# Zero-fill of the batch-0 weight staging buffer ahead of the raw weight loads on the Vector engine

A Trainium2 kernel in raw Bass, reviewed for correctness before it was run.

## The reference

~~~python
import numpy as np
import jax
import jax.numpy as jnp
def _softmax(x, axis=-1):
    return jax.nn.softmax(x, axis=axis)
def _gelu(x):
    return jax.nn.gelu(x, approximate=True)
def _silu(x):
    return jax.nn.silu(x)
def _sigmoid(x):
    return jax.nn.sigmoid(x)
def _layernorm(x, axis=-1, eps=1e-05):
    m = jnp.mean(x, axis=axis, keepdims=True)
    v = jnp.var(x, axis=axis, keepdims=True)
    return (x - m) / jnp.sqrt(v + eps)
def _scatter_add(tgt, idx, src, axis=0):
    return tgt.at[idx].add(src)
def _segment_sum(src, seg, n):
    return jax.ops.segment_sum(src, seg, n)
kernel_name = 'mk_dlrm_tower_d1_rec_r8_f53d0b'
def setup_inputs(seed: int=0):
    np.random.seed(seed)
    _w = jnp.asarray
    def _rec_inputs():
        import jax
        import jax.numpy as jnp
        _tk = jax.random.key(seed)
        dense_ctx = jax.random.normal(jax.random.fold_in(_tk, 190), (2048, 16), jnp.float32)
        ids = jnp.stack([jax.random.randint(jax.random.fold_in(_tk, 200 + f), (2048,), 0, v, jnp.int32) for f, v in enumerate([12500, 1000, 12500, 12500, 1250, 1250, 12500, 1250, 12500, 1000, 12500, 125000, 125000, 125000, 1000, 1250, 1250, 1250, 1250, 1000, 125000, 125000, 12500, 125000, 1000, 12500, 1000, 1250, 12500, 1000, 12500, 1000, 1000, 12500, 12500, 1000, 1250, 12500, 1250, 1000])], axis=1)
        tbl_0 = 0.05 * jax.random.normal(jax.random.fold_in(_tk, 500 + 0), (12500, 32), jnp.float32)
        tbl_1 = 0.05 * jax.random.normal(jax.random.fold_in(_tk, 500 + 1), (1000, 32), jnp.float32)
        tbl_2 = 0.05 * jax.random.normal(jax.random.fold_in(_tk, 500 + 2), (12500, 32), jnp.float32)
        tbl_3 = 0.05 * jax.random.normal(jax.random.fold_in(_tk, 500 + 3), (12500, 32), jnp.float32)
        tbl_4 = 0.05 * jax.random.normal(jax.random.fold_in(_tk, 500 + 4), (1250, 32), jnp.float32)
        tbl_5 = 0.05 * jax.random.normal(jax.random.fold_in(_tk, 500 + 5), (1250, 32), jnp.float32)
        tbl_6 = 0.05 * jax.random.normal(jax.random.fold_in(_tk, 500 + 6), (12500, 32), jnp.float32)
        tbl_7 = 0.05 * jax.random.normal(jax.random.fold_in(_tk, 500 + 7), (1250, 32), jnp.float32)
        tbl_8 = 0.05 * jax.random.normal(jax.random.fold_in(_tk, 500 + 8), (12500, 32), jnp.float32)
        tbl_9 = 0.05 * jax.random.normal(jax.random.fold_in(_tk, 500 + 9), (1000, 32), jnp.float32)
        tbl_10 = 0.05 * jax.random.normal(jax.random.fold_in(_tk, 500 + 10), (12500, 32), jnp.float32)
        tbl_11 = 0.05 * jax.random.normal(jax.random.fold_in(_tk, 500 + 11), (125000, 32), jnp.float32)
        tbl_12 = 0.05 * jax.random.normal(jax.random.fold_in(_tk, 500 + 12), (125000, 32), jnp.float32)
        tbl_13 = 0.05 * jax.random.normal(jax.random.fold_in(_tk, 500 + 13), (125000, 32), jnp.float32)
        tbl_14 = 0.05 * jax.random.normal(jax.random.fold_in(_tk, 500 + 14), (1000, 32), jnp.float32)
        tbl_15 = 0.05 * jax.random.normal(jax.random.fold_in(_tk, 500 + 15), (1250, 32), jnp.float32)
        tbl_16 = 0.05 * jax.random.normal(jax.random.fold_in(_tk, 500 + 16), (1250, 32), jnp.float32)
        tbl_17 = 0.05 * jax.random.normal(jax.random.fold_in(_tk, 500 + 17), (1250, 32), jnp.float32)
        tbl_18 = 0.05 * jax.random.normal(jax.random.fold_in(_tk, 500 + 18), (1250, 32), jnp.float32)
        tbl_19 = 0.05 * jax.random.normal(jax.random.fold_in(_tk, 500 + 19), (1000, 32), jnp.float32)
        tbl_20 = 0.05 * jax.random.normal(jax.random.fold_in(_tk, 500 + 20), (125000, 32), jnp.float32)
        tbl_21 = 0.05 * jax.random.normal(jax.random.fold_in(_tk, 500 + 21), (125000, 32), jnp.float32)
        tbl_22 = 0.05 * jax.random.normal(jax.random.fold_in(_tk, 500 + 22), (12500, 32), jnp.float32)
        tbl_23 = 0.05 * jax.random.normal(jax.random.fold_in(_tk, 500 + 23), (125000, 32), jnp.float32)
        tbl_24 = 0.05 * jax.random.normal(jax.random.fold_in(_tk, 500 + 24), (1000, 32), jnp.float32)
        tbl_25 = 0.05 * jax.random.normal(jax.random.fold_in(_tk, 500 + 25), (12500, 32), jnp.float32)
        tbl_26 = 0.05 * jax.random.normal(jax.random.fold_in(_tk, 500 + 26), (1000, 32), jnp.float32)
        tbl_27 = 0.05 * jax.random.normal(jax.random.fold_in(_tk, 500 + 27), (1250, 32), jnp.float32)
        tbl_28 = 0.05 * jax.random.normal(jax.random.fold_in(_tk, 500 + 28), (12500, 32), jnp.float32)
        tbl_29 = 0.05 * jax.random.normal(jax.random.fold_in(_tk, 500 + 29), (1000, 32), jnp.float32)
        tbl_30 = 0.05 * jax.random.normal(jax.random.fold_in(_tk, 500 + 30), (12500, 32), jnp.float32)
        tbl_31 = 0.05 * jax.random.normal(jax.random.fold_in(_tk, 500 + 31), (1000, 32), jnp.float32)
        tbl_32 = 0.05 * jax.random.normal(jax.random.fold_in(_tk, 500 + 32), (1000, 32), jnp.float32)
        tbl_33 = 0.05 * jax.random.normal(jax.random.fold_in(_tk, 500 + 33), (12500, 32), jnp.float32)
        tbl_34 = 0.05 * jax.random.normal(jax.random.fold_in(_tk, 500 + 34), (12500, 32), jnp.float32)
        tbl_35 = 0.05 * jax.random.normal(jax.random.fold_in(_tk, 500 + 35), (1000, 32), jnp.float32)
        tbl_36 = 0.05 * jax.random.normal(jax.random.fold_in(_tk, 500 + 36), (1250, 32), jnp.float32)
        tbl_37 = 0.05 * jax.random.normal(jax.random.fold_in(_tk, 500 + 37), (12500, 32), jnp.float32)
        tbl_38 = 0.05 * jax.random.normal(jax.random.fold_in(_tk, 500 + 38), (1250, 32), jnp.float32)
        tbl_39 = 0.05 * jax.random.normal(jax.random.fold_in(_tk, 500 + 39), (1000, 32), jnp.float32)
        _rk = jax.random.fold_in(_tk, 7)
        W_top1 = 0.0354441 * jax.random.normal(jax.random.fold_in(_tk, 801), (796, 512), jnp.float32)
        W_top2 = 0.0441942 * jax.random.normal(jax.random.fold_in(_tk, 802), (512, 256), jnp.float32)
        W_top3 = 0.0625 * jax.random.normal(jax.random.fold_in(_tk, 803), (256, 1), jnp.float32)
        b_top1 = jnp.zeros((512,), jnp.float32)
        b_top2 = jnp.zeros((256,), jnp.float32)
        return (dense_ctx, ids, tbl_0, tbl_1, tbl_2, tbl_3, tbl_4, tbl_5, tbl_6, tbl_7, tbl_8, tbl_9, tbl_10, tbl_11, tbl_12, tbl_13, tbl_14, tbl_15, tbl_16, tbl_17, tbl_18, tbl_19, tbl_20, tbl_21, tbl_22, tbl_23, tbl_24, tbl_25, tbl_26, tbl_27, tbl_28, tbl_29, tbl_30, tbl_31, tbl_32, tbl_33, tbl_34, tbl_35, tbl_36, tbl_37, tbl_38, tbl_39, W_top1, b_top1, W_top2, b_top2, W_top3)
    dense_ctx, ids, tbl_0, tbl_1, tbl_2, tbl_3, tbl_4, tbl_5, tbl_6, tbl_7, tbl_8, tbl_9, tbl_10, tbl_11, tbl_12, tbl_13, tbl_14, tbl_15, tbl_16, tbl_17, tbl_18, tbl_19, tbl_20, tbl_21, tbl_22, tbl_23, tbl_24, tbl_25, tbl_26, tbl_27, tbl_28, tbl_29, tbl_30, tbl_31, tbl_32, tbl_33, tbl_34, tbl_35, tbl_36, tbl_37, tbl_38, tbl_39, W_top1, b_top1, W_top2, b_top2, W_top3 = _rec_inputs()
    def _L0_rec_setup():
        import jax, jax.numpy as jnp
        import numpy as np
        NUM_FIELDS = 40
        _I_IDX, _J_IDX = np.triu_indices(NUM_FIELDS, k=1)
        key = jax.random.key(seed)
        k1, k2 = jax.random.split(key)
        batch, num_fields, embed_dim = (1024, NUM_FIELDS, 32)
        num_interactions = num_fields * (num_fields - 1) // 2
        embeddings = jax.random.normal(k1, (batch, num_fields, embed_dim), dtype=jnp.float32)
        W = jax.random.normal(k2, (num_interactions, embed_dim, embed_dim), dtype=jnp.float32)
        return {'embeddings': embeddings, 'W': W}
    _L0_rec_all = _L0_rec_setup()
    _L0_rec_in = {k: v for k, v in _L0_rec_all.items() if k in ('W',)}
    del _L0_rec_all
    return {'dense_ctx': dense_ctx, 'ids': ids, 'tbl_0': tbl_0, 'tbl_1': tbl_1, 'tbl_2': tbl_2, 'tbl_3': tbl_3, 'tbl_4': tbl_4, 'tbl_5': tbl_5, 'tbl_6': tbl_6, 'tbl_7': tbl_7, 'tbl_8': tbl_8, 'tbl_9': tbl_9, 'tbl_10': tbl_10, 'tbl_11': tbl_11, 'tbl_12': tbl_12, 'tbl_13': tbl_13, 'tbl_14': tbl_14, 'tbl_15': tbl_15, 'tbl_16': tbl_16, 'tbl_17': tbl_17, 'tbl_18': tbl_18, 'tbl_19': tbl_19, 'tbl_20': tbl_20, 'tbl_21': tbl_21, 'tbl_22': tbl_22, 'tbl_23': tbl_23, 'tbl_24': tbl_24, 'tbl_25': tbl_25, 'tbl_26': tbl_26, 'tbl_27': tbl_27, 'tbl_28': tbl_28, 'tbl_29': tbl_29, 'tbl_30': tbl_30, 'tbl_31': tbl_31, 'tbl_32': tbl_32, 'tbl_33': tbl_33, 'tbl_34': tbl_34, 'tbl_35': tbl_35, 'tbl_36': tbl_36, 'tbl_37': tbl_37, 'tbl_38': tbl_38, 'tbl_39': tbl_39, 'W_top1': W_top1, 'b_top1': b_top1, 'W_top2': W_top2, 'b_top2': b_top2, 'W_top3': W_top3, 'L0_rec_W': _L0_rec_in['W']}
def reference(dense_ctx, ids, tbl_0, tbl_1, tbl_2, tbl_3, tbl_4, tbl_5, tbl_6, tbl_7, tbl_8, tbl_9, tbl_10, tbl_11, tbl_12, tbl_13, tbl_14, tbl_15, tbl_16, tbl_17, tbl_18, tbl_19, tbl_20, tbl_21, tbl_22, tbl_23, tbl_24, tbl_25, tbl_26, tbl_27, tbl_28, tbl_29, tbl_30, tbl_31, tbl_32, tbl_33, tbl_34, tbl_35, tbl_36, tbl_37, tbl_38, tbl_39, W_top1, b_top1, W_top2, b_top2, W_top3, L0_rec_W):
    import jax
    import jax.numpy as jnp
    def _L0_rec_ref(embeddings, W):
        import jax, jax.numpy as jnp
        import numpy as np
        NUM_FIELDS = 40
        _I_IDX, _J_IDX = np.triu_indices(NUM_FIELDS, k=1)
        vi = embeddings[:, _I_IDX, :]
        vj = embeddings[:, _J_IDX, :]
        return jnp.einsum('bke,kef,bkf->bk', vi, W, vj)
    e = jnp.stack([tbl_0[ids[:, 0]], tbl_1[ids[:, 1]], tbl_2[ids[:, 2]], tbl_3[ids[:, 3]], tbl_4[ids[:, 4]], tbl_5[ids[:, 5]], tbl_6[ids[:, 6]], tbl_7[ids[:, 7]], tbl_8[ids[:, 8]], tbl_9[ids[:, 9]], tbl_10[ids[:, 10]], tbl_11[ids[:, 11]], tbl_12[ids[:, 12]], tbl_13[ids[:, 13]], tbl_14[ids[:, 14]], tbl_15[ids[:, 15]], tbl_16[ids[:, 16]], tbl_17[ids[:, 17]], tbl_18[ids[:, 18]], tbl_19[ids[:, 19]], tbl_20[ids[:, 20]], tbl_21[ids[:, 21]], tbl_22[ids[:, 22]], tbl_23[ids[:, 23]], tbl_24[ids[:, 24]], tbl_25[ids[:, 25]], tbl_26[ids[:, 26]], tbl_27[ids[:, 27]], tbl_28[ids[:, 28]], tbl_29[ids[:, 29]], tbl_30[ids[:, 30]], tbl_31[ids[:, 31]], tbl_32[ids[:, 32]], tbl_33[ids[:, 33]], tbl_34[ids[:, 34]], tbl_35[ids[:, 35]], tbl_36[ids[:, 36]], tbl_37[ids[:, 37]], tbl_38[ids[:, 38]], tbl_39[ids[:, 39]]], axis=1)
    z = _L0_rec_ref(e, L0_rec_W)
    z = z.reshape(z.shape[0], -1)
    h = jnp.concatenate([z, dense_ctx], axis=1)
    h = jnp.maximum(h @ W_top1 + b_top1, 0.0)
    h = jnp.maximum(h @ W_top2 + b_top2, 0.0)
    y = h @ W_top3
    return y
_drawn_inputs = setup_inputs
def setup_inputs(seed=0):
    import zlib
    import numpy as np
    out = dict(_drawn_inputs(seed))
    spreads = {'b_top1': (0.0, 0.1), 'b_top2': (0.0, 0.1)}
    factors = {}
    for name, (base, spread) in spreads.items():
        noise = np.random.default_rng([zlib.crc32(name.encode()), seed]).standard_normal(out[name].shape)
        drawn = base * np.exp(spread * noise) if base else spread * noise
        out[name] = jnp.asarray(drawn.astype(out[name].dtype))
    for name, factor in factors.items():
        out[name] = (out[name] * factor).astype(out[name].dtype)
    return out
~~~

## The kernel before

This version failed with a data race:

~~~text
RaceCondition: Single-core race (core 0)
WRITE(w_raw0) without proper synchronization with prior op WRITE(w_raw0) which is DVE instruction #1, but this WRITE is only synchronized with DVE instructions through #0.
Prior Instruction I-1481 : DVE Memset out=[dt.float32@w_raw0_set:[[1280, 32], [1, 1280]]] mode=Const constant=0 
Current Instruction I-1482 : DVE Memset out=[dt.float32@w_raw0_set:[[1280, 128], [1, 128]]] mode=Const constant=0 
~~~

~~~python
import numpy as np
import concourse.bass as bass
from concourse import mybir
from contextlib import ExitStack
FP32 = mybir.dt.float32
FP32R = mybir.dt.float32r
INT32 = mybir.dt.int32
ALU = mybir.AluOpType
ACT = mybir.ActivationFunctionType
P = 128
BATCH, FIELDS, DIM = 2048, 40, 32
DENSE, HID1, HID2 = 16, 512, 256
PAIRS = FIELDS * (FIELDS - 1) // 2
HALVES = 2
TB = HALVES * P
TILES = BATCH // TB
PER = P // DIM
STAGES = FIELDS // PER
LEFTS = FIELDS - 1
GROUPS = [(c, m) for c in range(STAGES) for m in range(c + 1)]
NG = len(GROUPS)
GROUPS_BEFORE = [c * (c + 1) // 2 for c in range(STAGES + 1)]
Z_SLOTS = P // (PER * PER)
Z_BLOCKS = -(-NG // Z_SLOTS)
SCRATCH = 4096
PROD_SLOTS = 3
TURNS = 3
def lefts(c, m):
    return [i for i in range(PER * m, PER * m + PER) if i < PER * c + PER - 1]
def first_stage(i):
    return (i + 1) // PER
def chunk_at(i, c):
    return sum(STAGES - first_stage(x) for x in range(i)) + c - first_stage(i)
CHUNKS = chunk_at(LEFTS - 1, STAGES - 1) + 1
def pair(i, j):
    return i * FIELDS - i * (i + 1) // 2 + j - i - 1
def new_lefts(c):
    return [i for i in range(PER * c - 1, PER * c + PER - 1) if i >= 0]
PE_BATCHES = 4
BATCH_ORDER = [0, 4, 5, 1, 6, 2, 7, 3, 8, 9]
def pieces(c):
    width = STAGES - c
    parts = -(-width // PER)
    cuts = [width * x // parts for x in range(parts + 1)]
    return [(i, a, b - a) for i in new_lefts(c) for a, b in zip(cuts, cuts[1:])]
PIECES = [(c, *piece) for c in range(PE_BATCHES) for piece in pieces(c)]
PIECES_TO = [sum(x[0] <= c for x in PIECES) for c in range(PE_BATCHES)]
def jobs_of(first, last):
    jobs = {k: [] for k in range(NG)}
    if first:
        for p, (c, *_) in enumerate(PIECES[PIECES_TO[0]:], PIECES_TO[0]):
            at = (p - PIECES_TO[c - 1]) * c // len(pieces(c))
            jobs[GROUPS_BEFORE[c - 1] + at].append(("piece", p, 0))
    for c in range(1, STAGES if last else STAGES + 1):
        for x in range(TURNS):
            m = min(c - 1, x + 1) if c < STAGES else STAGES - 1 - TURNS + x
            jobs[GROUPS_BEFORE[c - 1] + m].append(("turn", c, x))
    for t in range(Z_BLOCKS - 1):
        for m in range(HID1 // P):
            jobs[Z_SLOTS * (t + 1) + 3 + m].append(("hid1", t, m))
    if not first:
        for m in range(HID1 // P):
            jobs[2 + m].append(("hid1", Z_BLOCKS - 1, m))
        for k, job in ((14, ("hid2", 0, 0)), (15, ("hid2", 0, 1)), (19, ("hid2", 1, 0)),
                       (20, ("hid2", 1, 1)), (25, ("out", 0, 0))):
            jobs[k].append(job)
    return jobs
JOBS = {(first, last): jobs_of(first, last) for first, last in ((True, False), (False, False), (False, True))}
TAIL = HID2 // P + 1
def z_rows():
    rows = np.full((P, Z_BLOCKS), PAIRS + DENSE, np.int32)
    for k, (c, m) in enumerate(GROUPS):
        for i in lefts(c, m):
            for s in range(PER):
                if PER * c + s > i:
                    rows[P // PER * (i % PER) + PER * (k % Z_SLOTS) + s, k // Z_SLOTS] = pair(i, PER * c + s)
    for d in range(DENSE):
        rows[P // PER * (d // PER) + PER * (Z_SLOTS - 1) + d % PER, Z_BLOCKS - 1] = PAIRS + d
    return rows
def constants():
    ones = np.zeros((P, Z_SLOTS, P // PER), np.float32)
    for p in range(P):
        for r in range(Z_SLOTS):
            ones[p, r, PER * r + p // DIM] = 1.0
    copy2 = np.zeros((PER, DIM, PER + 2, DIM), np.float32)
    for e in range(DIM):
        copy2[:, e, 2:4, e] = 1.0
    return {"ident": np.eye(P, dtype=np.float32), "ones": ones, "z_rows": z_rows(),
            "copy2": copy2.reshape(P, (PER + 2) * DIM)}
def dlrm_tower_kernel(nc, ids, tables, dense, w_pairs, w_top1, b_top1, w_top2, b_top2, w_top3,
                      ident_in, ones_in, z_rows_in, copy2_in, out):
    ids_v = ids.rearrange("(t h p) f -> p t h f", p=P, h=HALVES)
    dense_v = dense.rearrange("(t h p) (a d) -> t h p a d", p=P, h=HALVES, a=PER)
    out_v = out.rearrange("(t b) o -> t o b", b=TB)
    w2_v = w_top2.rearrange("(t p) n -> p t n", p=P)
    w_v = w_pairs.rearrange("k e f -> e k f")
    ctx = ExitStack()
    with ctx:
        def sb(name, shape, dt=FP32):
            return ctx.enter_context(nc.sbuf_tensor(name, shape, dt))
        def pb(name, shape):
            return ctx.enter_context(nc.psum_tensor(name, shape, FP32))
        def sem(name):
            return ctx.enter_context(nc.semaphore(name))
        w_split = sb("w_split", [P, CHUNKS, P], FP32R)
        w1 = sb("w1", [P, Z_BLOCKS, HID1])
        w3 = sb("w3", [P, HID2 // P])
        b1 = sb("b1", [P, HID1 // P])
        b2 = sb("b2", [P, HID2 // P])
        ident = sb("ident_sb", [P, P])
        ones = sb("ones_sb", [P, Z_SLOTS, P // PER])
        rows_sb = sb("rows_sb", [P, Z_BLOCKS], INT32)
        ids_all = sb("ids_all", [P, TILES, HALVES, FIELDS], INT32)
        wide = (STAGES * P, (STAGES - PE_BATCHES) * P, (STAGES - PE_BATCHES - 1) * P)
        with nc.sbuf_tensor("w_raw0", [P, wide[0]], FP32) as raw0:
            pass
        w_lo0 = sb("w_lo0", [P, wide[0]], FP32R)
        w_raw = [raw0] + [sb(f"w_raw{x}", [P, wide[x]]) for x in (1, 2)]
        with nc.sbuf_tensor("w_hi0", [P, wide[0]], FP32R) as hi0:
            pass
        h2_y = sb("h2_y", [P, wide[0]])
        w_hi = [hi0] + [sb(f"w_hi{x}", [P, wide[x]], FP32R) for x in (1, 2)]
        copy2 = sb("copy2_sb", [P, (PER + 2) * DIM], FP32R)
        ids_now = sb("ids_now", [P, HALVES, FIELDS], INT32)
        rows = sb("rows", [P, STAGES, HALVES, PER * DIM])
        hilo = sb("hilo", [P, 2, HALVES * PER, 2, 2, DIM], FP32R)
        stack = sb("stack", [P, LEFTS, TB], FP32R)
        right = sb("right", [P, 2, TB])
        prod = sb("prod", [P, PROD_SLOTS, PER, TB])
        dense_pad = sb("dense_pad", [P, HALVES, PER, P // PER])
        z = sb("z", [P, 2, TB])
        h1 = w_raw[0][:, 0:HID1 // P * TB].rearrange("p (m b) -> p m b", b=TB)
        h2 = h2_y[:, 0:HID2 // P * TB].rearrange("p (m b) -> p m b", b=TB)
        y = h2_y[0:1, HID2 // P * TB:HID2 // P * TB + TB]
        w2 = [w_raw[1 + x][:, 0:2 * HID2].rearrange("p (t n) -> p t n", n=HID2) for x in range(2)]
        copy2_raw = prod[:, 0, 0, 0:(PER + 2) * DIM]
        t_ps = [pb(f"t_ps{s}", [P, PER, TB]) for s in range(2)]
        z_ps = pb("z_ps", [P, 2, TB])
        h1_ps = pb("h1_ps", [P, HID1 // P, TB])
        piece_ps = [h1_ps[:, 2 * x:2 * x + 2, :].rearrange("p m b -> p (m b)") for x in range(2)]
        aux_ps = pb("aux_ps", [P, 2, TB])
        ids_loaded = sem("ids_loaded")
        consts_loaded = sem("consts_loaded")
        mlp_loaded = sem("mlp_loaded")
        rows_loaded = sem("rows_loaded")
        w1_zeroed = sem("w1_zeroed")
        w1_loaded = sem("w1_loaded")
        raw_zeroed = sem("raw_zeroed")
        dense_zeroed = sem("dense_zeroed")
        dense_loaded = sem("dense_loaded")
        copy2_loaded = sem("copy2_loaded")
        copy2_ready = sem("copy2_ready")
        raw_loaded = [sem(f"raw_loaded{x}") for x in range(3)]
        lo_placed = [None] + [sem(f"lo_placed{x}") for x in (1, 2)]
        hi_placed = [None] + [sem(f"hi_placed{x}") for x in (1, 2)]
        piece_filled = sem("piece_filled")
        piece_taken = sem("piece_taken")
        w_hi_made = sem("w_hi_made")
        w_lo_made = sem("w_lo_made")
        ids_copied = sem("ids_copied")
        stages_begun = sem("stages_begun")
        gathered = [sem(f"gathered{c}") for c in range(STAGES)]
        hi_ready = sem("hi_ready")
        hilo_ready = sem("hilo_ready")
        turned = sem("turned")
        turn_taken = sem("turn_taken")
        t_ready = sem("t_ready")
        prod_ready = sem("prod_ready")
        prod_used = sem("prod_used")
        z_whole = sem("z_whole")
        z_taken = sem("z_taken")
        z_used = sem("z_used")
        h1_taken = sem("h1_taken")
        tail_filled = sem("tail_filled")
        tail_taken = sem("tail_taken")
        y_free = sem("y_free")
        y_stored = sem("y_stored")
        block = ctx.enter_context(nc.Block())
        CONSTS, MLP_LOADS = 2, 5
        STAGE_INC = 16 * PER * HALVES
        STAGE_TURNS = STAGES * TURNS
        def slot(c):
            return 0 if c < PE_BATCHES else 1 + (c - PE_BATCHES) % 2
        def before(c):
            return [x for x in range(c) if slot(x) == slot(c)]
        def batch(c):
            for i in new_lefts(c):
                q = i + 1 - PER * c
                yield i, q, slice(q * DIM, (q + 1) * DIM)
        def raw_loads(c):
            return sum(16 * len(new_lefts(x)) for x in before(c) + [c])
        def placed(c):
            return 2 * raw_loads(c)
        def made(c):
            return BATCH_ORDER.index(c) + 1
        @block.sync
        def _(sp):
            sp.dma_start(ids_all[:, :, :, :], ids_v).then_inc(ids_loaded, 16)
            def load_batch(c):
                for i, q, at in batch(c):
                    sp.dma_start(
                        w_raw[slot(c)][at, q * DIM:(STAGES - c) * P].rearrange("e (k f) -> e k f", f=DIM),
                        w_v[:, pair(i, i + 1):pair(i, i + 1) + FIELDS - 1 - i, :],
                    ).then_inc(raw_loaded[slot(c)], 16)
            def place_batch(c):
                sp.wait_ge(w_lo_made, made(c))
                for part, of, to in ((1, w_raw[slot(c)][:, :], lo_placed),
                                     (0, w_hi[slot(c)][:, :].bitcast(FP32), hi_placed)):
                    for i, _, at in batch(c):
                        for q in (2 * part, 2 * part + 1):
                            sp.dma_start(w_split[q * DIM:(q + 1) * DIM, chunk_at(i, c):
                                                 chunk_at(i, STAGES - 1) + 1, :].bitcast(FP32),
                                         of[at, 0:(STAGES - c) * P].rearrange("p (c x) -> p c x", x=P),
                                         ).then_inc(to[slot(c)], 16)
            def load_dense(n):
                for h in range(HALVES):
                    sp.dma_start(dense_pad[:, h, :, P // PER - PER:P // PER],
                                 dense_v[n, h]).then_inc(dense_loaded, 16)
            sp.wait_ge(raw_zeroed, 1)
            load_batch(0)
            load_batch(PE_BATCHES)
            load_batch(PE_BATCHES + 1)
            sp.wait_ge(dense_zeroed, 1)
            load_dense(0)
            for c in range(PE_BATCHES, STAGES):
                place_batch(c)
                if c - PE_BATCHES + 1 < PE_BATCHES:
                    sp.wait_ge(piece_filled, PIECES_TO[c - PE_BATCHES])
                    load_batch(c - PE_BATCHES + 1)
                if c + 2 < STAGES:
                    sp.wait_ge(lo_placed[slot(c)], placed(c))
                    load_batch(c + 2)
            for x, c in enumerate((STAGES - 2, STAGES - 1)):
                sp.wait_ge(lo_placed[slot(c)], placed(c))
                sp.dma_start(w2[slot(c) - 1], w2_v[:, 2 * (slot(c) - 1):2 * slot(c), :]).then_inc(mlp_loaded, 16)
            with sp.Fori(1, TILES) as n:
                sp.wait_ge(z_whole, n)
                load_dense(n)
                sp.wait_ge(tail_taken, n * TAIL)
                sp.dma_start(out_v[n - 1], y).then_inc(y_stored, 16)
                sp.wait_ge(y_stored, n * 16)
                sp.sem_inc(y_free, 1)
            sp.wait_ge(tail_taken, TILES * TAIL)
            sp.dma_start(out_v[TILES - 1], y).then_inc(y_stored, 16)
            sp.wait_ge(y_stored, 16 * TILES)
        @block.gpsimd
        def _(pool):
            pool.wait_ge(ids_loaded, 16)
            def copy_ids(n, half):
                fields = slice(half * FIELDS // 2, (half + 1) * FIELDS // 2)
                nc.gpsimd.tensor_copy(ids_now[:, :, fields], ids_all[:, n, :, fields]).then_inc(ids_copied, 1)
                pool.wait_ge(ids_copied, n * 2 + half + 1)
            def tile(n, first):
                for c in range(STAGES):
                    if c in (0, 2):
                        half = c // 2
                        if not first:
                            for x in range(half * STAGES // 2, (half + 1) * STAGES // 2):
                                pool.wait_ge(gathered[x], n * STAGE_INC)
                        copy_ids(n, half)
                    if not first:
                        pool.wait_ge(turned, n * STAGE_TURNS + TURNS * (c + 1) - STAGE_TURNS)
                    pool.sem_inc(stages_begun, 1)
                    for f in range(PER):
                        for h in range(HALVES):
                            field = PER * c + f
                            nc.gpsimd.indirect_dma_start(
                                rows[:, c, h, f * DIM:(f + 1) * DIM], None, tables[field],
                                bass.IndirectOffsetOnAxis(ap=ids_now[:, h, field:field + 1], axis=0),
                            ).then_inc(gathered[c], 16)
                    if first and c == 2:
                        pool.wait_ge(rows_loaded, 16)
                        pool.wait_ge(w1_zeroed, 1)
                        for t in range(Z_BLOCKS):
                            nc.gpsimd.indirect_dma_start(
                                w1[:, t, :], None, w_top1,
                                bass.IndirectOffsetOnAxis(ap=rows_sb[:, t:t + 1], axis=0),
                                bounds_check=PAIRS + DENSE - 1, oob_is_err=False,
                            ).then_inc(w1_loaded, 16)
            tile(0, True)
            with pool.Fori(1, TILES) as n:
                tile(n, False)
        @block.scalar
        def _(act):
            act.dma_start(ident[:, :], ident_in).then_inc(consts_loaded, 16)
            act.dma_start(ones[:, :, :], ones_in).then_inc(consts_loaded, 16)
            act.dma_start(copy2_raw, copy2_in).then_inc(copy2_loaded, 16)
            act.dma_start(rows_sb[:, :], z_rows_in).then_inc(rows_loaded, 16)
            def load_mlp():
                with nc.allow_non_contiguous_dma(reason="a few columns of 128 values"):
                    act.dma_start(w3[:, :], w_top3.rearrange("(t p) o -> p (t o)", p=P)).then_inc(mlp_loaded, 16)
                    act.dma_start(b1[:, :], b_top1.rearrange("(t p) -> p t", p=P)).then_inc(mlp_loaded, 16)
                    act.dma_start(b2[:, :], b_top2.rearrange("(t p) -> p t", p=P)).then_inc(mlp_loaded, 16)
            def weights_hi(c):
                act.wait_ge(raw_loaded[slot(c)], raw_loads(c))
                if slot(c) and before(c):
                    act.wait_ge(hi_placed[slot(c)], placed(before(c)[-1]))
                cols = slice(0, (STAGES - c) * P)
                nc.scalar.activation(w_hi[slot(c)][:, cols], w_raw[slot(c)][:, cols],
                                     ACT.Copy).then_inc(w_hi_made, 1)
            def take_piece(p):
                c, i, first, chunks = PIECES[p]
                at = chunk_at(i, c) + first
                act.wait_ge(piece_filled, p + 1)
                nc.scalar.activation(w_split[:, at:at + chunks, :].rearrange("p c x -> p (c x)"),
                                     piece_ps[p % 2][:, 0:chunks * P], ACT.Copy).then_inc(piece_taken, 1)
            def rows_hi(n, c, fresh):
                act.wait_ge(gathered[c % STAGES], n * STAGE_INC + STAGE_INC * (1 + c // STAGES))
                if not fresh:
                    act.wait_ge(turned, n * STAGE_TURNS + TURNS * (c - 1))
                src = rows[:, c % STAGES].rearrange("p h (f e) -> p (h f) e", e=DIM)
                nc.scalar.activation(hilo[:, c % 2, :, :, 0, :],
                                     src.unsqueeze(2).to_broadcast([P, HALVES * PER, 2, DIM]),
                                     ACT.Copy).then_inc(hi_ready, 1)
            def take_turn(n, c, x, fresh):
                act.wait_ge(turned, n * STAGE_TURNS + TURNS * c + x + 1)
                if x < TURNS - 1:
                    i = PER * (c % STAGES) + 2 * x
                    wide = min(2, LEFTS - i)
                    nc.scalar.activation(stack[:, i:i + wide, :], aux_ps[:, 0:wide, :],
                                         ACT.Copy).then_inc(turn_taken, 1)
                else:
                    if not fresh:
                        act.wait_ge(prod_ready, n * NG + (GROUPS_BEFORE[c - 1] if c else
                                                          GROUPS_BEFORE[STAGES - 1] - NG))
                    nc.scalar.activation(right[:, c % 2, :], aux_ps[:, 0, :],
                                         ACT.Copy).then_inc(turn_taken, 1)
            def take_z(n, first, t):
                if t < Z_BLOCKS - 1:
                    act.wait_ge(prod_used, n * NG + Z_SLOTS * (t + 1))
                else:
                    act.wait_ge(z_whole, n + 1)
                if t >= 2:
                    act.wait_ge(z_used, n * Z_BLOCKS + t - 1)
                elif not first:
                    act.wait_ge(z_used, n * Z_BLOCKS)
                nc.scalar.activation(z[:, t % 2, :], z_ps[:, 0, :], ACT.Copy).then_inc(z_taken, 1)
            def take_h1(n):
                act.wait_ge(z_used, n * Z_BLOCKS)
                for m in range(HID1 // P):
                    last = nc.scalar.activation(h1[:, m, :], h1_ps[:, m, :], ACT.Relu, bias=b1[:, m:m + 1])
                last.then_inc(h1_taken, 1)
            def take_tail(n, kind, m):
                act.wait_ge(tail_filled, n * TAIL + (m + 1 if kind == "hid2" else TAIL) - TAIL)
                if kind == "hid2":
                    nc.scalar.activation(h2[:, m, :], aux_ps[:, 0, :], ACT.Relu,
                                         bias=b2[:, m:m + 1]).then_inc(tail_taken, 1)
                else:
                    act.wait_ge(y_free, n)
                    nc.scalar.activation(y, aux_ps[0:1, 0, :], ACT.Copy).then_inc(tail_taken, 1)
            def tile(n, first, last):
                if not first:
                    take_z(n - 1, False, Z_BLOCKS - 1)
                for k, (c, m) in enumerate(GROUPS):
                    if first and m == 0 and c + 1 < PE_BATCHES:
                        weights_hi(c + 1)
                    if m == 0 and not (last and c == STAGES - 1):
                        rows_hi(n, c + 1, fresh=first and c == 0)
                    for kind, x, y_ in JOBS[first, last][k]:
                        if kind == "piece":
                            take_piece(x)
                        elif kind == "turn":
                            take_turn(n, x, y_, fresh=first and x == 1)
                        elif kind == "hid1" and x == Z_BLOCKS - 1 and y_ == HID1 // P - 1:
                            take_h1(n)
                        elif kind == "out" or (kind == "hid2" and y_ == 1):
                            take_tail(n, kind, x)
                    if k > 0 and k % Z_SLOTS == 0:
                        take_z(n, first, k // Z_SLOTS - 1)
                    if first and m == 0 and PE_BATCHES + 2 + c < STAGES:
                        weights_hi(PE_BATCHES + 2 + c)
            act.wait_ge(copy2_loaded, 16)
            nc.scalar.activation(copy2[:, :], copy2_raw, ACT.Copy).then_inc(copy2_ready, 1)
            weights_hi(0)
            weights_hi(PE_BATCHES)
            for p in range(PIECES_TO[0]):
                take_piece(p)
            weights_hi(PE_BATCHES + 1)
            rows_hi(0, 0, fresh=True)
            load_mlp()
            for x in range(TURNS):
                take_turn(0, 0, x, fresh=True)
            tile(0, True, False)
            act.wait_ge(mlp_loaded, 16 * MLP_LOADS)
            with act.Fori(1, TILES - 1) as n:
                tile(n, False, False)
            tile(TILES - 1, False, True)
            take_z(TILES - 1, False, Z_BLOCKS - 1)
            take_h1(TILES)
            for kind, m in [("hid2", m) for m in range(HID2 // P)] + [("out", 0)]:
                take_tail(TILES, kind, m)
        @block.vector
        def _(dve):
            nc.vector.memset(w_raw[0][0:DIM, :], 0.0)
            for x in range(3):
                last = nc.vector.memset(w_raw[x][:, 0:P], 0.0)
            last.then_inc(raw_zeroed, 1)
            nc.vector.memset(dense_pad[:, :, :, :], 0.0).then_inc(dense_zeroed, 1)
            dve.sem_inc(y_free, 1)
            def weights_lo(c):
                dve.wait_ge(w_hi_made, made(c))
                cols = slice(0, (STAGES - c) * P)
                raw = w_raw[slot(c)][:, cols]
                nc.vector.tensor_tensor(w_lo0[:, cols] if c < PE_BATCHES else raw, raw,
                                        w_hi[slot(c)][:, cols].bitcast(FP32),
                                        ALU.subtract).then_inc(w_lo_made, 1)
            def rows_lo(n, c):
                dve.wait_ge(hi_ready, n * STAGES + c + 1)
                src = rows[:, c % STAGES].rearrange("p h (f e) -> p (h f) e", e=DIM)
                nc.vector.tensor_tensor(hilo[:, c % 2, :, :, 1, :],
                                        src.unsqueeze(2).to_broadcast([P, HALVES * PER, 2, DIM]),
                                        hilo[:, c % 2, :, :, 0, :].bitcast(FP32),
                                        ALU.subtract).then_inc(hilo_ready, 1)
            def tile(n, first, last):
                for k, (c, m) in enumerate(GROUPS):
                    if m == 0:
                        dve.wait_ge(turn_taken, n * STAGE_TURNS + TURNS * (c + 1))
                    g = len(lefts(c, m))
                    dve.wait_ge(t_ready, n * NG + k + 1)
                    if k >= PROD_SLOTS:
                        dve.wait_ge(prod_used, n * NG + k + 1 - PROD_SLOTS)
                    elif k == 0 and not first:
                        dve.wait_ge(prod_used, n * NG)
                    nc.vector.tensor_tensor(
                        prod[:, k % PROD_SLOTS, 0:g, :], t_ps[k % 2][:, 0:g, :],
                        right[:, c % 2, :].unsqueeze(1).to_broadcast([P, g, TB]),
                        ALU.mult).then_inc(prod_ready, 1)
                    if first and m == 0 and c + 1 < PE_BATCHES:
                        weights_lo(c + 1)
                    if m == 0 and not (last and c == STAGES - 1):
                        rows_lo(n, c + 1)
                    if first and m == 0 and PE_BATCHES + 2 + c < STAGES:
                        weights_lo(PE_BATCHES + 2 + c)
            weights_lo(0)
            weights_lo(PE_BATCHES)
            weights_lo(PE_BATCHES + 1)
            rows_lo(0, 0)
            nc.vector.memset(w1[:, :, :], 0.0).then_inc(w1_zeroed, 1)
            tile(0, True, False)
            with dve.Fori(1, TILES - 1) as n:
                tile(n, False, False)
            tile(TILES - 1, False, True)
        @block.tensor
        def _(pe):
            def fill_piece(p):
                c, i, first, chunks = PIECES[p]
                q = i + 1 - PER * c
                at, cols = slice(q * DIM, (q + 1) * DIM), slice(first * P, (first + chunks) * P)
                if p == 0 or PIECES[p - 1][0] != c:
                    pe.wait_ge(w_lo_made, made(c))
                if p >= 2:
                    pe.wait_ge(piece_taken, p - 1)
                to = piece_ps[p % 2][:, 0:chunks * P]
                nc.tensor.matmul(to, copy2[at, 2 * DIM:(PER + 2) * DIM], w_hi[0][at, cols],
                                 start=True, stop=False, tile_position=(q * DIM, 0))
                nc.tensor.matmul(to, copy2[at, 0:P], w_lo0[at, cols],
                                 start=False, stop=True, tile_position=(q * DIM, 0),
                                 ).then_inc(piece_filled, 1)
            def transform(n, first, k):
                c, m = GROUPS[k]
                if m == 0:
                    pe.wait_ge(turn_taken, n * STAGE_TURNS + TURNS * c + TURNS - 1)
                    if first:
                        if c < PE_BATCHES:
                            pe.wait_ge(piece_taken, PIECES_TO[c])
                        else:
                            pe.wait_ge(lo_placed[slot(c)], placed(c))
                            pe.wait_ge(hi_placed[slot(c)], placed(c))
                if k >= 2:
                    pe.wait_ge(prod_ready, n * NG + k - 1)
                elif not first:
                    pe.wait_ge(prod_ready, n * NG)
                for i in lefts(c, m):
                    last = nc.tensor.matmul(t_ps[k % 2][:, i % PER, :], w_split[:, chunk_at(i, c), :],
                                            stack[:, i, :], start=True, stop=True)
                last.then_inc(t_ready, 1)
            def sum_products(n, first, k):
                c, m = GROUPS[k]
                t, z_slot = divmod(k, Z_SLOTS)
                pe.wait_ge(prod_ready, n * NG + k + 1)
                if z_slot == 0 and not (first and t == 0):
                    pe.wait_ge(z_taken, n * Z_BLOCKS + t)
                in_block = range(Z_SLOTS * t, min(Z_SLOTS * t + Z_SLOTS, NG))
                for i in lefts(c, m):
                    a = i % PER
                    at = [x for x in in_block if len(lefts(*GROUPS[x])) > a]
                    last = nc.tensor.matmul(
                        z_ps[a * DIM:(a + 1) * DIM, 0, :], ones[:, z_slot, :], prod[:, k % PROD_SLOTS, a, :],
                        start=(k == at[0]), stop=(k == at[-1] and t < Z_BLOCKS - 1),
                        tile_position=(0, a * DIM))
                last.then_inc(prod_used, 1)
            def add_dense(n):
                pe.wait_ge(dense_loaded, n * 16 * HALVES + 16 * HALVES)
                for h in range(HALVES):
                    for a in range(PER):
                        last = nc.tensor.matmul(
                            z_ps[a * DIM:(a + 1) * DIM, 0, h * P:(h + 1) * P],
                            dense_pad[:, h, a, :], ident[:, :], start=False, stop=(h == HALVES - 1),
                            tile_position=(0, a * DIM))
                last.then_inc(z_whole, 1)
            def turn(n, c, x):
                pe.wait_ge(hilo_ready, n * STAGES + c + 1)
                src_c, i = c % STAGES, PER * (c % STAGES) + 2 * x
                if x < TURNS - 1:
                    for d in range(min(2, LEFTS - i)):
                        for h in range(HALVES):
                            src = hilo[:, c % 2, h * PER + 2 * x + d].rearrange("p r q e -> p (r q e)")
                            last = nc.tensor.transpose(aux_ps[:, d, h * P:(h + 1) * P],
                                                       src.bitcast(FP32), ident[:, :])
                else:
                    for h in range(HALVES):
                        last = nc.tensor.transpose(aux_ps[:, 0, h * P:(h + 1) * P],
                                                   rows[:, src_c, h, :], ident[:, :])
                last.then_inc(turned, 1)
            def hid1(t, m):
                return nc.tensor.matmul(h1_ps[:, m, :], w1[:, t, m * P:(m + 1) * P], z[:, t % 2, :],
                                        start=(t == 0 and m % 2 == 0), stop=(t == Z_BLOCKS - 1),
                                        skip_group_check=True)
            def hid2(m, half):
                for t in (2 * half, 2 * half + 1):
                    last = nc.tensor.matmul(aux_ps[:, 0, :], w2[half][:, t % 2, m * P:(m + 1) * P], h1[:, t, :],
                                            start=(t == 0), stop=(t == HID1 // P - 1))
                return last
            def out_row():
                for t in range(HID2 // P):
                    last = nc.tensor.matmul(aux_ps[0:1, 0, :], w3[:, t:t + 1], h2[:, t, :],
                                            start=(t == 0), stop=(t == HID2 // P - 1))
                return last
            def first_layer(n, first, t, m):
                if m == 0:
                    if first and t == 0:
                        pe.wait_ge(w1_loaded, 16 * Z_BLOCKS)
                    pe.wait_ge(z_taken, n * Z_BLOCKS + t + 1)
                    if t == 0 and not first:
                        pe.wait_ge(h1_taken, n)
                last = hid1(t, m)
                if m == HID1 // P - 1:
                    last.then_inc(z_used, 1)
            def tail(n, kind, m, half):
                if kind == "hid2":
                    if m == 0 and half == 0:
                        pe.wait_ge(h1_taken, n)
                    elif half == 0:
                        pe.wait_ge(tail_taken, n * TAIL + m - TAIL)
                    last = hid2(m, half)
                    if half == 1:
                        last.then_inc(tail_filled, 1)
                else:
                    pe.wait_ge(tail_taken, n * TAIL - 1)
                    out_row().then_inc(tail_filled, 1)
            def tile(n, first, last_tile):
                tail_before = False
                taken = 0
                for k, (c, m) in enumerate(GROUPS):
                    transform(n, first, k)
                    if k >= 2:
                        sum_products(n, first, k - 2)
                    elif k == 0 and not first:
                        sum_products(n - 1, False, NG - 1)
                        add_dense(n - 1)
                    for kind, x, y_ in JOBS[first, last_tile][k]:
                        if kind == "piece":
                            fill_piece(x)
                        elif kind == "turn":
                            pe.wait_ge(turn_taken, n * STAGE_TURNS + TURNS * x + y_)
                            if tail_before:
                                pe.wait_ge(tail_taken, n * TAIL + taken - TAIL)
                                tail_before = False
                            turn(n, x, y_)
                        elif kind == "hid1":
                            if x == Z_BLOCKS - 1:
                                pe.wait_ge(z_taken, n * Z_BLOCKS)
                                last = hid1(x, y_)
                                if y_ == HID1 // P - 1:
                                    last.then_inc(z_used, 1)
                            else:
                                first_layer(n, first, x, y_)
                        else:
                            if not tail_before:
                                turns = sum(j[0] == "turn" for kk in range(k + 1)
                                            for j in JOBS[first, last_tile][kk])
                                pe.wait_ge(turn_taken, n * STAGE_TURNS + TURNS + turns)
                            tail(n, kind, x, y_)
                            tail_before = True
                            taken = x + 1 if kind == "hid2" else TAIL
                sum_products(n, first, NG - 2)
            pe.wait_ge(consts_loaded, 16 * CONSTS)
            pe.wait_ge(copy2_ready, 1)
            for p in range(PIECES_TO[0]):
                fill_piece(p)
            for x in range(TURNS):
                if x:
                    pe.wait_ge(turn_taken, x)
                turn(0, 0, x)
            tile(0, True, False)
            pe.wait_ge(mlp_loaded, 16 * MLP_LOADS)
            with pe.Fori(1, TILES - 1) as n:
                tile(n, False, False)
            tile(TILES - 1, False, True)
            sum_products(TILES - 1, False, NG - 1)
            add_dense(TILES - 1)
            pe.wait_ge(z_taken, TILES * Z_BLOCKS)
            for m in range(HID1 // P):
                last = hid1(Z_BLOCKS - 1, m)
            last.then_inc(z_used, 1)
            pe.wait_ge(turn_taken, TILES * STAGE_TURNS)
            for m in range(HID2 // P):
                for half in range(2):
                    tail(TILES, "hid2", m, half)
            tail(TILES, "out", 0, 0)
def kernel(**inputs):
    import concourse.bacc as bacc
    from concourse.bass_utils import run_bass_kernel_spmd
    nc = bacc.Bacc("TRN2", target_bir_lowering=False, num_devices=1, dynamic_dma_scratch_size=SCRATCH)
    names = ["ids"] + [f"tbl_{f}" for f in range(FIELDS)] + [
        "dense_ctx", "L0_rec_W", "W_top1", "b_top1", "W_top2", "b_top2", "W_top3"]
    arrays = {f"in_{name}": np.ascontiguousarray(inputs[name]) for name in names}
    arrays |= {f"const_{name}": a for name, a in constants().items()}
    args = [nc.dram_tensor(name, a.shape, mybir.dt.from_np(a.dtype), kind="ExternalInput").ap()
            for name, a in arrays.items()]
    out = nc.dram_tensor("out", (BATCH, 1), FP32, kind="ExternalOutput").ap()
    dlrm_tower_kernel(nc, args[0], args[1:1 + FIELDS], *args[1 + FIELDS:], out)
    r = run_bass_kernel_spmd(nc, [arrays], core_ids=[0])
    return r.results[0]["out"]
~~~

## The change

The staging buffers for the pairwise weights must hold zeros wherever the strided loads leave gaps: the first column block of each buffer, and the 32-partition band that batch 0 never loads. The change splits the zeroing of `w_raw0` into two rectangles that meet without overlapping. One covers columns 128 to 1279 of partitions 0 to 31, and the other covers columns 0 to 127 of all partitions. The last memset still signals `raw_zeroed` before any load starts.

~~~diff
--- before.py
+++ after.py
@@ -390,9 +390,9 @@
             for kind, m in [("hid2", m) for m in range(HID2 // P)] + [("out", 0)]:
                 take_tail(TILES, kind, m)
         @block.vector
         def _(dve):
-            nc.vector.memset(w_raw[0][0:DIM, :], 0.0)
+            nc.vector.memset(w_raw[0][0:DIM, P:STAGES * P], 0.0)
             for x in range(3):
                 last = nc.vector.memset(w_raw[x][:, 0:P], 0.0)
             last.then_inc(raw_zeroed, 1)
             nc.vector.memset(dense_pad[:, :, :, :], 0.0).then_inc(dense_zeroed, 1)
~~~

## The check

The check is the build for the chip, then a run in the instruction-level simulator with its race detector on. The run must end, and the outputs must be finite and agree with the reference within bounds. The ways it can end:

A. it passes
B. a data race: two accesses to the same memory (SBUF, PSUM or DRAM) that nothing orders, a PSUM bank conflict among them
C. a semaphore race: a wait that different increments can meet, or an increment or clear that is not ordered with a wait and can change what the wait sees
D. deadlock or hang: instructions wait on each other for ever, whether the build finds the cycle, the simulator stops, or the run times out
E. NaN or inf turns up in an output or on the way
F. wrong values: finite, but they differ from the reference by more than the check allows
G. a read of memory that was never written or still holds another tile's data, or an access out of bounds
H. the build refuses the kernel: no space, an operand or instruction that the hardware rules do not allow, or a check of the builder such as low-precision accumulation
I. the chip stops the program with an error

## The review, before the run

**The changed memsets.** `w_raw[0][0:DIM, P:STAGES * P]` covers partitions 0-31, columns 128-1279. The loop's `w_raw[x][:, 0:P]` covers columns 0-127 of all partitions. The two are disjoint, so no Vector write follows another into the same bytes unsynchronised.

Coverage is still complete. Batch 0 has lefts 0, 1, 2 at q = 1, 2, 3, so partitions 0-31 are never loaded but `weights_hi(0)` reads them. The other bands load from column `q * DIM` (at most 96), below the 128 zeroed columns. `raw_zeroed` rides on the fourth memset and covers the three before it. SP waits for it before any load.

**Slot 0 reuse (`w_raw0`, `w_lo0`, later `h1`).**
- `w_lo0` takes the space `w_raw0` gave up, so the subtract is in place.
- SP reloads only after `piece_filled` reaches 9, 21 and 29, so PE has finished with lo and hi.
- ACT's next `weights_hi` needs `raw_loaded[0]` at 112, 176 and 240 (48 + 64 per batch), which orders the overwrite of `w_hi0`.
- Unloaded low columns stay zero, because 0 - 0 is written back.
- `take_h1` waits for `z_used`, which PE raises after every piece.

**Slots 1 and 2.** Each batch loads 64 and places 128 per part, matching `placed(c)` = 128, 256, 384. Reload waits for `lo_placed`, and the hi rewrite waits for `hi_placed` of the previous batch. The `w2` loads come after the final `lo_placed`. Increments of a later batch cannot meet an earlier wait.

**Batch order.** ACT and DVE both run 0, 4, 5, 1, 6, 2, 7, 3, 8, 9, as `BATCH_ORDER` says.

**Pieces.** There are 9 + 12 + 8 + 8 = 37, each at most 512 columns, so one bank. Fill p waits for `piece_taken >= p - 1`. `h1_ps` is free for layer one: all pieces fall at k <= 5, PE waits for 37 at k = 6, and `hid1` starts at k = 11.

**Startup deadlock, least trusted.** DVE stalls in `weights_lo(6)`, (7), (8) and (9) until ACT has finished that step's pieces and turns. PE serves those using `w_lo_made` and `hilo_ready`, which DVE raises earlier in the same step (`weights_lo(c + 1)`, then `rows_lo`). SP's chain needs only `piece_filled` from the previous step and `w_lo_made` values already reached. Steps k = 0, 1, 3 and 6 all close.

**Steady state.**
- `t_ps`: `prod_ready >= k - 1` before reuse. `prod`: three slots against `prod_used`.
- `right`: `prod_ready` through `GROUPS_BEFORE[c - 1]`.
- `hilo`: `rows_hi` waits for all turns of stage c - 2.
- `stack`: stage 10 turns at k = 51-53, after the last reader at k = 45.
- `rows` and `ids_now`: Pool waits for `turned` and for the earlier `gathered`, and waits on its own `ids_copied`.
- `z`, `z_ps`: 7 increments of `z_taken` and `z_used` per tile.
- `aux_ps`: tails at k = 14, 15, 19, 20, 25. Turns fall at 11-13, 16-18, 22-24, so none splits an open group.
- `y_free`: 1 from DVE plus 7 from SP gives the 8 needed. Turns total 3 + 7 * 30 + 27 = 240.

**PSUM bits.** The Trainium skill's "PSUM — Partial Sum Buffer" page says a first matmul clears a whole bank per quadrant. `hid1` starts only for even m, so its bank-mate overwrites cleanly. `sum_products` starts once per quadrant per block, using the first group that reaches it. Dense columns accumulate into rows already set.

**Same-engine hazards.** The Trainium skill's "VectorE: DVE Perf Modes" page says the drain does not protect a same-engine read-after-write. Remaining Vector and Scalar rewrites reach back through another engine's semaphore. The four `take_h1` writes are disjoint.

**Layout and numerics.** `copy2` puts hi on rows 0-63 and lo on 64-127, matching `place_batch` and the hi, lo, hi, lo order of `stack`. That yields all four split products. `z_rows` matches the slot and quadrant mapping. Absent rows use index 796, beyond the bound, and keep zero weights. Staging columns, `z_ps` and `dense_pad` are written before being read.

**Build.** The earlier version reached the race detector, and the new slice adds no new operand form.

Chances: A 0.80, B 0.08, C 0.02, D 0.03, E 0.01, F 0.03, G 0.01, H 0.01, I 0.01

Forecast: A

## The result

The version read memory that it had not written, or went out of bounds.

~~~text
RuntimeError: Attempt to read data for sbuf tensor w_raw0 (id: 15) accessed memory that's potentially conflicting with
  - w_lo0 (line 100, 
~~~

## The repair

A later version passed the same check. Against the failing version:

~~~diff
--- before.py
+++ after.py
@@ -225,7 +225,7 @@
             for c in range(PE_BATCHES, STAGES):
                 place_batch(c)
                 if c - PE_BATCHES + 1 < PE_BATCHES:
-                    sp.wait_ge(piece_filled, PIECES_TO[c - PE_BATCHES])
+                    sp.wait_ge(raw_zeroed, 2 + c - PE_BATCHES)
                     load_batch(c - PE_BATCHES + 1)
                 if c + 2 < STAGES:
                     sp.wait_ge(lo_placed[slot(c)], placed(c))
@@ -397,6 +397,9 @@
             last.then_inc(raw_zeroed, 1)
             nc.vector.memset(dense_pad[:, :, :, :], 0.0).then_inc(dense_zeroed, 1)
             dve.sem_inc(y_free, 1)
+            def zero_again(c):
+                dve.wait_ge(piece_filled, PIECES_TO[c - 1])
+                nc.vector.memset(w_raw[0][:, 0:P], 0.0).then_inc(raw_zeroed, 1)
             def weights_lo(c):
                 dve.wait_ge(w_hi_made, made(c))
                 cols = slice(0, (STAGES - c) * P)
@@ -431,10 +434,13 @@
                         rows_lo(n, c + 1)
                     if first and m == 0 and PE_BATCHES + 2 + c < STAGES:
                         weights_lo(PE_BATCHES + 2 + c)
+                    if first and m == c and c + 2 < PE_BATCHES:
+                        zero_again(c + 2)
             weights_lo(0)
             weights_lo(PE_BATCHES)
             weights_lo(PE_BATCHES + 1)
             rows_lo(0, 0)
+            zero_again(1)
             nc.vector.memset(w1[:, :, :], 0.0).then_inc(w1_zeroed, 1)
             tile(0, True, False)
             with dve.Fori(1, TILES - 1) as n:
~~~

## Which parts matter

Each of these was run through the same check:

- only the part of the repair at lines 228 to 228 (from `sp.wait_ge(piece_filled, PIECES_TO[c - PE_BATCHES])`) of the failing version: deadlocked ("DeadlockException: Deadlock detected! / simulate(): machine quiescent with 20 timeline(s) still parked — deadlock: /   core 0 I-1500: parked on SemWait { wait: SyncWait { sync_type: semaphore, id: 120, ant_name: Some("w_hi_made"), wait_mode: sem_ge_imm, wait_value: Some(4), wait_reg: None }, receive_overhead_ns: 7 }")
- only the part of the repair at lines 400 to 400 (from `def weights_lo(c):`) of the failing version: read memory that it had not written, or went out of bounds, as before
- the repair without its part at lines 228 to 228 (from `sp.wait_ge(piece_filled, PIECES_TO[c - PE_BATCHES])`) of the failing version: failed with a data race ("RaceCondition: Single-core race (core 0) / WRITE(w_raw0) without proper synchronization with prior op WRITE(w_raw0) which is DVE instruction #10, but this WRITE is only synchronized with DVE instructions through #7. The current op is SDMA packets on HWDGE queue of SP (qSPDynamicHW) engines 0,1,2,3,4,5,6,7,8,9,10,11,12,13,14,15 (#30 on engine 0). / Prior Instruction I-1496 : DVE Memset wait:S[piece_filled]>=9 out=[dt.float32@w_raw0_set:[[1280, 128], [1, 128]]] mode=Const constant=0  update:S[raw_zeroed]++1")
- the repair without its part at lines 434 to 434 (from `weights_lo(0)`) of the failing version: deadlocked ("DeadlockException: Deadlock detected! / simulate(): machine quiescent with 10 timeline(s) still parked — deadlock: /   core 0 I-113: parked on SemWait { wait: SyncWait { sync_type: semaphore, id: 106, ant_name: Some("raw_zeroed"), wait_mode: sem_ge_imm, wait_value: Some(3), wait_reg: None }, receive_overhead_ns: 0 }")
- the repair without its part at lines 438 to 438 (from `nc.vector.memset(w1[:, :, :], 0.0).then_inc(w1_zeroed, 1)`) of the failing version: deadlocked ("DeadlockException: Deadlock detected! / simulate(): machine quiescent with 21 timeline(s) still parked — deadlock: /   core 0 I-1500: parked on SemWait { wait: SyncWait { sync_type: semaphore, id: 120, ant_name: Some("w_hi_made"), wait_mode: sem_ge_imm, wait_value: Some(4), wait_reg: None }, receive_overhead_ns: 7 }")

## Why

**The fault.** The alias behind it was already in the version before the change. That version stopped at the overlapping start-up memsets and reported nothing later. The changed slice removed that race and is not the cause here.

`with nc.sbuf_tensor("w_raw0", [P, wide[0]], FP32) as raw0: pass` gives the space back at once. The next allocation, `w_lo0`, has the same shape and 4-byte elements. The message names these two tensors as potentially conflicting.

**Order of events.**
1. The Vector engine zeroes columns 0-127 of `w_raw0`, and SP loads batch 0 into it.
2. `weights_hi(0)` reads `w_raw0`. Then `weights_lo(0)` writes all 1280 columns through the other name, `w_lo0[:, cols] if c < PE_BATCHES else raw`. The bytes now belong to `w_lo0`.
3. After `piece_filled` reaches 9, SP runs `load_batch(1)` into `w_raw0`, starting each band at column `q * DIM`. Not loaded are columns 0-31 of partitions 32-63, 0-63 of partitions 64-95 and 0-95 of partitions 96-127.
4. `weights_hi(1)` reads `w_raw[slot(c)][:, cols]` from column 0 on all partitions. It meets the unloaded bytes, which `w_lo0` wrote last, and the read is refused.

The printed message is cut and names no instruction. By code order `weights_hi(1)` is the first read of `w_raw0` after a write through `w_lo0`; `weights_lo(1)` waits for it. Batches 2 and 3 have the same gaps.

**The repair.** `zero_again(c)` writes `w_raw[0][:, 0:P]` through `w_raw0` before batches 1, 2 and 3. The gaps end at column 95, so 128 columns cover them. It first waits for `PIECES_TO[c - 1]`, so PE has finished with `w_lo0`. The SP wait becomes `raw_zeroed` 2, 3 and 4, which puts each load after its memset and still, through the Vector engine, after the pieces.

**What the parts show.**
- The definition at line 400 alone is never called and fails as before.
- Line 228 alone deadlocks. SP stands before `load_batch(1)` needing `raw_zeroed` 2, and the only increment is the start-up one. ACT is at `weights_hi(1)`, waiting for that load. DVE is at `weights_lo(1)`, waiting for `w_hi_made` 4, the parked wait shown.
- Without line 228, the load races the new memset. SP's wait for `w_lo_made` 2 reaches DVE only through `weights_lo(4)`. Counting from the first start-up memset as #1, that is #7 and the new memset is #10, as the message says.
- Without `zero_again(1)` there is a cycle. The next increment would come from `zero_again(2)`, which stands after `weights_lo(1)` in DVE's code. `weights_lo(1)` needs ACT's `weights_hi(1)`, which needs SP's `load_batch(1)`, and that stands behind `raw_zeroed` 2.
- Without the calls in `tile`, SP parks at `raw_zeroed` 3. ACT's waits up to `weights_hi(1)` can all be met by then, so batch 1 was very likely read without refusal.

All four parts belong to the repair. The memsets answer the message; line 228 orders them.

**Cure or silence.** The stale bytes were already zero: `weights_lo` wrote 0 - 0 there. The repair therefore changes which tensor the bytes belong to, not their value. It satisfies the check properly and corrects no number.

**Not settled.** Whether the memsets for batches 2 and 3 are each needed for the read check has not been run in isolation, because removing their calls meets the wait counts first. A single tensor used under both names was not run.

## On a chip

Probably no harm: by the code, the aliased bytes are zeros left by subtracting zero from zero, and engines address memory, not tensor names, so `weights_hi(1)` would read the zeros it needs. This rests on the code alone; no chip run is shown, and what is shown is only the simulator's objection.

## The review in hindsight

The review saw every fact of the code that was needed. It wrote that "`w_lo0` takes the space `w_raw0` gave up, so the subtract is in place" and then closed the case with "Unloaded low columns stay zero, because 0 - 0 is written back." That is right about the values. It assumed without checking that bytes written as `w_lo0` may later be read as `w_raw0`.

The later line "Staging columns, `z_ps` and `dense_pad` are written before being read" did not ask through which tensor the last write went.

Four places in the code show it before any run. The two allocations share space. The output of `weights_lo` goes to `w_lo0` for batches 0 to 3. `load_batch` starts at `q * DIM`. `weights_hi` reads from column 0. For batch 1 this leaves up to 96 columns of a band whose last writer is `w_lo0`.

The review's check of the new slice was right: the two rectangles are disjoint, and the earlier race did not return. But a version that stops at its first Vector instructions says nothing about how the code behind them runs, so G at 0.01 was too low.

## What to carry to other kernels

When two tensors share bytes, find for each read the tensor through which every byte was last written, not only the value it holds; a partial reload leaves the gaps belonging to the other tensor. Zeros laid down once at start-up may not serve later rounds if an aliased write covers them in between; here the values survived, but the read was refused. A memset added for a later round must be ordered before the load that overwrites part of it, as the run without line 228 shows, and its increments must match the waits, as the deadlocked runs show. A fix for an early failure lets later code run for the first time, so review that code as new.
